# A change to a kernel

A Trainium2 kernel in Tile. Each change is traced through the code before it is run; then its result is given, and at the end why.

## The inputs

From the reference program:

~~~python
kernel_name = 'mk_conv_attn_hybrid_d4_conv_nhwc96_6cbbf9'
~~~

The reference program's inputs, by name, type and shape:

~~~text
x: float32 [4, 64, 64, 96]
L0_conv_W_in: float32 [384, 96]
L0_conv_conv_w: float32 [192, 192, 3, 3]
L0_conv_conv_b: float32 [192]
L0_conv_x_proj_w: float32 [38, 192]
L0_conv_dt_proj_w: float32 [192, 6]
L0_conv_dt_proj_b: float32 [192]
L0_conv_A_logs: float32 [192, 16]
L0_conv_Ds: float32 [192]
L0_conv_W_out: float32 [96, 192]
L1_conv_dw_kernel: float32 [3, 3, 1, 96]
L1_conv_dw_bias: float32 [96]
L1_conv_pw_kernel: float32 [1, 1, 96, 96]
L1_conv_pw_bias: float32 [96]
L1_conv_gamma: float32 [96]
L1_conv_beta: float32 [96]
L1_conv_moving_mean: float32 [96]
L1_conv_moving_var: float32 [96]
L2_attn_Wqkv: float32 [96, 288]
L2_attn_bqkv: float32 [288]
L2_attn_Wff: float32 [96, 96]
L2_attn_bff: float32 [96]
L2_ffn_W1: float32 [384, 96]
L2_ffn_b1: float32 [384]
L2_ffn_W2: float32 [96, 384]
L2_ffn_b2: float32 [96]
L3_attn_w1: float32 [192, 96]
L3_attn_bn1_gamma: float32 [192]
L3_attn_bn1_beta: float32 [192]
L3_attn_bn1_mean: float32 [192]
L3_attn_bn1_var: float32 [192]
L3_attn_r: float32 [192, 192]
L3_attn_i: float32 [192, 192]
L3_attn_rb: float32 [192]
L3_attn_ib: float32 [192]
L3_attn_w2: float32 [96, 192]
L3_attn_bn2_gamma: float32 [96]
L3_attn_bn2_beta: float32 [96]
L3_attn_bn2_mean: float32 [96]
L3_attn_bn2_var: float32 [96]
L3_ffn_W1: float32 [384, 96]
L3_ffn_b1: float32 [384]
L3_ffn_W2: float32 [96, 384]
L3_ffn_b2: float32 [96]
~~~

## The kernel

This version passes the check below.

~~~python
from contextlib import ExitStack
import numpy as np
import concourse.bass as bass
import concourse.tile as tile
from concourse import mybir
from concourse._compat import with_exitstack
F32 = mybir.dt.float32
F16 = mybir.dt.float16
F8 = mybir.dt.float8e5
AF = mybir.ActivationFunctionType
ALU = mybir.AluOpType
PSUM = bass.MemoryType.PSUM
DRAM = bass.MemoryType.DRAM
NB = 4
HW = 64
L = HW * HW
C = 96
DI = 192
NS = 16
NG = DI // 8
RK = 6
BLK = 512
NBLK = L // BLK
RPB = BLK // HW
HID = 384
N1 = 64
def conv_taps():
    return [(1, 1)] + [(y, x) for y in range(3) for x in range(3) if (y, x) != (1, 1)]
def tap_window(ky, kx, r0):
    dy, dx = ky - 1, kx - 1
    ra, rb = max(0, -dy - r0), min(RPB, HW - dy - r0)
    ca, cb = max(0, -dx), min(HW, HW - dx)
    return dy, dx, ra, rb, ca, cb
CH = 1024
NCH = L // CH
@with_exitstack
def layer0(ctx: ExitStack, tc: tile.TileContext, a: dict, x1):
    nc = tc.nc
    cp = ctx.enter_context(tc.tile_pool(name="a_const", bufs=1))
    big = ctx.enter_context(tc.tile_pool(name="a_big", bufs=1))
    wk = ctx.enter_context(tc.tile_pool(name="a_work", bufs=1))
    dr = ctx.enter_context(tc.tile_pool(name="a_dram", bufs=1, space=DRAM))
    ps = ctx.enter_context(tc.tile_pool(name="a_psum", bufs=1, space=PSUM))
    def const(name, shape, src):
        t = cp.tile(shape, F32, tag=name, name=name)
        nc.sync.dma_start(t, src)
        return t
    gavg = const("gavg", [C, C], a["gavg"])
    w_in = const("w_in", [C, 2 * DI], a["w_inT"])
    conv_w = const("conv_w", [C, 2, 9, DI], a["convT"])
    conv_b = const("conv_b", [C, 2], a["conv_b"])
    xproj = const("xproj", [C, 2, RK + 2 * NS], a["xprojT"])
    dt_w = const("dt_w", [RK, DI], a["dt_wT"])
    dt_b = const("dt_b", [C, 2], a["dt_b"])
    w_out = const("w_out", [C, 2, C], a["w_outT"])
    red = const("red", [128, 32], a["red"])
    d4 = const("d4", [C, 2], a["ds"])
    nega = const("nega", [128, NG], a["a_logs"])
    nc.vector.tensor_scalar(d4, d4, 4.0, None, ALU.mult)
    nc.scalar.activation(nega, nega, AF.Exp)
    one = cp.tile([C, 2], F32, tag="one", name="one")
    nc.vector.memset(one[:, 0:1], 1.0)
    nc.vector.memset(one[:, 1:2], -1.0)
    nc.vector.tensor_scalar(nega, nega, -1.0, None, ALU.mult)
    def dram(name, shape):
        return [dr.tile(shape, F32, tag=f"{name}{b}", name=f"{name}{b}") for b in range(NB)]
    delta_s = [dram("delta_s", [DI, L]), dram("deltaT_s", [DI, L])]
    du_s = [dram("du_s", [DI, L]), dram("duT_s", [DI, L])]
    bc_s = [dram("bc_s", [2 * NS, L]), dram("bcT_s", [2 * NS, L])]
    y_s = [dram("y_s", [DI, L]), dram("yT_s", [DI, L])]
    y2_s = dram("y2_s", [DI, L])
    ud_s = dram("ud_s", [DI, L])
    sz_s = dram("sz_s", [DI, L])
    def k2(name, shape=(C, BLK)):
        return wk.tile(list(shape), F32, tag="k2", name=name, bufs=11)
    def k10(name):
        return wk.tile([C, RPB + 2, HW], F32, tag="k10", name=name, bufs=2)
    def pre_psum(name, rows=C, cols=BLK):
        t = ps.tile([128, BLK], F32, tag="pre", name=name, bufs=3)
        return t[:rows, :cols]
    ordered = [False]
    def natural_exp():
        ins = nc.scalar.preload_act_table_set("natural_log_exp_and_others")
        if not ordered[0]:
            tc.keep_in_program_order(ins)
    def turn(src, dst):
        n = src.shape[0]
        yield "short"
        t = wk.tile([C, L], F32, tag="turn", name="turn")
        nc.sync.dma_start(t[:n, :], src)
        for q in range(NCH):
            yield "short"
            o = wk.tile([C, CH], F32, tag="turned", name="turned", bufs=2)
            w = CH // HW
            nc.scalar.copy(
                o[:n, :].rearrange("p (w h) -> p w h", h=HW),
                t[:n, :].rearrange("p (h w) -> p w h", w=HW)[:, q * w : (q + 1) * w, :],
            )
            nc.scalar.dma_start(dst[:, q * CH : (q + 1) * CH], o[:n, :])
    def pre(b):
        x = a["xT"][:, b * L : (b + 1) * L]
        stats = wk.tile([C, NBLK, 6], F32, tag="stats", name="stats")
        for i in range(0, NBLK, 2):
            yield "short"
            for k in (i, i + 1):
                xs = k2("xs")
                nc.sync.dma_start(xs, x[:, k * BLK : (k + 1) * BLK])
                nc.vector.bn_stats(stats[:, k, :], xs)
        yield "short"
        mv = wk.tile([C, 2], F32, tag="mv", name="mv")
        nc.vector.bn_aggr(mv, stats.rearrange("p a b -> p (a b)"))
        gn = wk.tile([C, 4], F32, tag="gn", name="gn", bufs=2)
        pm = pre_psum("pm", C, 1)
        nc.tensor.matmul(pm, lhsT=gavg, rhs=mv[:, 0:1], start=True, stop=True)
        yield "short"
        nc.vector.tensor_copy(gn[:, 2:3], pm)
        nc.vector.tensor_tensor(gn[:, 3:4], mv[:, 0:1], gn[:, 2:3], ALU.subtract)
        nc.vector.tensor_tensor(gn[:, 3:4], gn[:, 3:4], gn[:, 3:4], ALU.mult)
        nc.vector.tensor_tensor(gn[:, 3:4], gn[:, 3:4], mv[:, 1:2], ALU.add)
        pv = pre_psum("pv", C, 1)
        nc.tensor.matmul(pv, lhsT=gavg, rhs=gn[:, 3:4], start=True, stop=True)
        yield "short"
        nc.vector.tensor_scalar(gn[:, 3:4], pv, 1e-5, None, ALU.add)
        yield "long"
        nc.scalar.activation(gn[:, 3:4], gn[:, 3:4], AF.Sqrt)
        natural_exp()
        yield "short"
        nc.vector.reciprocal(gn[:, 0:1], gn[:, 3:4])
        nc.vector.tensor_tensor(gn[:, 1:2], gn[:, 2:3], gn[:, 0:1], ALU.mult)
        nc.vector.tensor_scalar(gn[:, 1:2], gn[:, 1:2], -1.0, None, ALU.mult)
        def rows_of(i):
            r0 = RPB * i
            return r0, max(r0 - 1, 0), min(r0 + RPB + 1, HW)
        def load_x(i):
            _, lo, hi = rows_of(i)
            xb = k10("xb")
            nc.sync.dma_start(
                xb[:, : hi - lo, :], x[:, lo * HW : hi * HW].rearrange("p (r w) -> p r w", w=HW)
            )
            return xb
        nxt = load_x(0)
        late = []
        for i in range(NBLK):
            r0, lo, hi = rows_of(i)
            n = hi - lo
            cols = slice(i * BLK, (i + 1) * BLK)
            def store(dst, src):
                late.append((dst, src))
            def flush():
                for dst, src in late:
                    nc.sync.dma_start(dst, src)
                late.clear()
            yield "short"
            flush()
            xb = nxt
            nc.scalar.activation(
                xb[:, :n, :], xb[:, :n, :], AF.Identity, scale=gn[:, 0:1], bias=gn[:, 1:2]
            )
            if i + 1 < NBLK:
                nxt = load_x(i + 1)
            xp = wk.tile([C, 2, RPB + 2, HW], F32, tag="xp", name="xp")
            parts = ((0, 5), (5, n))
            def project(c):
                ps_ = []
                for ra, rb in parts:
                    p = pre_psum("p_xp", C, (rb - ra) * HW)
                    nc.tensor.matmul(
                        p, lhsT=w_in[:, c * C : (c + 1) * C], rhs=xb[:, ra:rb, :],
                        start=True, stop=True,
                    )
                    ps_.append(p)
                return ps_
            def projected(c, ps_):
                for (ra, rb), p in zip(parts, ps_):
                    nc.scalar.copy(xp[:, c, ra:rb, :], p.rearrange("p (r w) -> p r w", w=HW))
            p0 = project(0)
            yield "short"
            projected(0, p0)
            p1 = project(1)
            yield "short"
            projected(1, p1)
            u = wk.tile([C, 2, BLK], F32, tag="u", name="u", bufs=2)
            def conv(oc):
                p = pre_psum("p_conv")
                pr = p.rearrange("p (r w) -> p r w", w=HW)
                todo = [(t, kc) for t in conv_taps() for kc in range(2)]
                for k, ((ky, kx), kc) in enumerate(todo):
                    dy, dx, ra, rb, ca, cb = tap_window(ky, kx, r0)
                    at = r0 + dy - lo
                    nc.tensor.matmul(
                        pr[:, ra:rb, ca:cb],
                        lhsT=conv_w[:, kc, ky * 3 + kx, oc * C : (oc + 1) * C],
                        rhs=xp[:, kc, at + ra : at + rb, ca + dx : cb + dx],
                        start=(k == 0), stop=(k == len(todo) - 1),
                    )
                return p
            def gate(c):
                p = pre_psum("p_z")
                nc.tensor.matmul(
                    p, lhsT=w_in[:, DI + c * C : DI + (c + 1) * C],
                    rhs=xb[:, r0 - lo : r0 - lo + RPB, :], start=True, stop=True,
                )
                return p
            pc = [conv(0)]
            yield "short"
            pc.append(conv(1))
            yield "short"
            pz = [gate(0)]
            yield "long"
            nc.scalar.activation(u[:, 0, :], pc[0], AF.Silu, bias=conv_b[:, 0:1])
            pz.append(gate(1))
            nc.scalar.activation(u[:, 1, :], pc[1], AF.Silu, bias=conv_b[:, 1:2])
            for c in range(2):
                sz = k2("sz")
                nc.scalar.activation(sz, pz[c], AF.Silu)
                nc.scalar.dma_start(sz_s[b][c * C : (c + 1) * C, cols], sz)
            natural_exp()
            yield "short"
            for c in range(2):
                ud = k2("ud")
                nc.scalar.mul(ud, u[:, c, :], d4[:, c : c + 1])
                nc.scalar.dma_start(ud_s[b][c * C : (c + 1) * C, cols], ud)
            px = pre_psum("p_xd", RK + 2 * NS)
            for c in range(2):
                nc.tensor.matmul(
                    px, lhsT=xproj[:, c, :], rhs=u[:, c, :], start=(c == 0), stop=(c == 1)
                )
            yield "short"
            xd = k2("xd", (RK + 2 * NS, BLK))
            nc.scalar.copy(xd, px)
            nc.scalar.dma_start(bc_s[0][b][:, cols], xd[RK : RK + 2 * NS, :])
            def step(c):
                p = pre_psum("p_dt")
                nc.tensor.matmul(
                    p, lhsT=dt_w[:, c * C : (c + 1) * C], rhs=xd[:RK, :], start=True, stop=True
                )
                return p
            def exponentials(c, p):
                e, r = k2("e"), k2("r")
                nc.scalar.activation(e, p, AF.Abs, bias=dt_b[:, c : c + 1])
                nc.scalar.activation(r, p, AF.Relu, bias=dt_b[:, c : c + 1])
                nc.scalar.activation(e, e, AF.Exp, scale=-1.0)
                return e, r
            def logarithms(e):
                w, lg = k2("w"), k2("lg")
                nc.scalar.activation(w, e, AF.Identity, bias=one[:, 0:1])
                nc.scalar.activation(lg, w, AF.Ln)
                nc.scalar.activation(w, w, AF.Identity, bias=one[:, 1:2])
                return w, lg
            def sums(c, e, r, w, lg):
                rows = slice(c * C, (c + 1) * C)
                nc.gpsimd.tensor_tensor(w, w, e, ALU.subtract)
                nc.gpsimd.tensor_tensor(r, r, lg, ALU.add)
                yield "short"
                nc.gpsimd.tensor_tensor(r, r, w, ALU.subtract)
                store(delta_s[0][b][rows, cols], r)
                du = k2("du")
                nc.gpsimd.tensor_tensor(du, r, u[:, c, :], ALU.mult)
                store(du_s[0][b][rows, cols], du)
            pd = step(0)
            yield "short"
            e0, r0_ = exponentials(0, pd)
            pd = step(1)
            yield "short"
            w0, lg0 = logarithms(e0)
            yield "short"
            e1, r1 = exponentials(1, pd)
            for k in sums(0, e0, r0_, w0, lg0):
                yield k
                flush()
                w1, lg1 = logarithms(e1)
            yield "short"
            flush()
            for k in sums(1, e1, r1, w1, lg1):
                yield k
        yield "short"
        flush()
    def turns(b):
        yield from turn(bc_s[0][b], bc_s[1][b])
        for c in range(2):
            rows = slice(c * C, (c + 1) * C)
            yield from turn(delta_s[0][b][rows, :], delta_s[1][b][rows, :])
            yield from turn(du_s[0][b][rows, :], du_s[1][b][rows, :])
    def turn_back(b):
        for c in range(2):
            rows = slice(c * C, (c + 1) * C)
            yield from turn(y_s[1][b][rows, :], y2_s[b][rows, :])
    def post(b):
        def load(i, c):
            rows, cols = slice(c * C, (c + 1) * C), slice(i * BLK, (i + 1) * BLK)
            ts = []
            for name, src in (("y_in", y_s[0]), ("u_in", ud_s), ("y2_in", y2_s), ("sz_in", sz_s)):
                t = k2(name)
                nc.sync.dma_start(t, src[b][rows, cols])
                ts.append(t)
            return ts
        yield "short"
        held = load(0, 0)
        for i in range(NBLK):
            cols = slice(i * BLK, (i + 1) * BLK)
            p = pre_psum("p_out")
            for c in range(2):
                yield "short"
                y, u, y2, sz = held
                if (i, c) != (NBLK - 1, 1):
                    held = load(i + c, 1 - c)
                nc.gpsimd.tensor_tensor(y, y, u, ALU.add)
                nc.gpsimd.tensor_tensor(y, y, y2, ALU.add)
                yield "short"
                nc.gpsimd.tensor_tensor(y, y, sz, ALU.mult)
                nc.tensor.matmul(p, lhsT=w_out[:, c, :], rhs=y, start=(c == 0), stop=(c == 1))
            xr = k2("xr")
            nc.sync.dma_start(xr, a["xT"][:, b * L + i * BLK : b * L + (i + 1) * BLK])
            yield "short"
            nc.vector.tensor_tensor(xr, p, xr, ALU.add)
            nc.scalar.activation(xr, xr, AF.Relu)
            nc.scalar.dma_start(x1[b][:, cols], xr)
    def chunk(q):
        return slice(q * CH, (q + 1) * CH)
    halves = [(b, o) for b in range(NB) for o in ((0, 1) if b < NB - 1 else (1, 0))]
    phases = [(b, g, o) for b, o in halves for g in range(NG)]
    N = len(phases)
    dls, Bs, Ss, reps, pys = {}, {}, {}, {}, {}
    def load_delta(n, q):
        if n < N:
            b, g, o = phases[n]
            t = dls[n, q] = big.tile([128, CH], F32, tag="dl", name="dl", bufs=6)
            nc.sync.dma_start(
                t, delta_s[o][b][g * 8 : g * 8 + 8, chunk(q)].unsqueeze(0).broadcast_to([NS, 8, CH])
            )
    def load_du(n, q):
        if n < N:
            b, g, o = phases[n]
            t = Bs[n, q] = big.tile([128, CH], F32, tag="B", name="B", bufs=8)
            nc.sync.dma_start(
                t, du_s[o][b][g * 8 : g * 8 + 8, chunk(q)].unsqueeze(0).broadcast_to([NS, 8, CH])
            )
    def load_rep(h, k, q):
        if h < len(halves):
            b, o = halves[h]
            t = reps[h, k, q] = big.tile([128, CH], F32, tag=f"rep{k}", name=f"rep{k}", bufs=NCH)
            nc.sync.dma_start(
                t,
                bc_s[o][b][k * NS : (k + 1) * NS, chunk(q)].unsqueeze(1).broadcast_to([NS, 8, CH]),
            )
    def times_b(n, q):
        if n < N:
            nc.gpsimd.tensor_tensor(Bs[n, q], Bs[n, q], reps[n // NG, 0, q], ALU.mult)
    def times_c(n, q):
        if n >= 0:
            nc.gpsimd.tensor_tensor(Ss[n, q], Ss[n, q], reps[n // NG, 1, q], ALU.mult)
    def decay(n, q):
        if n < N:
            pa = ps.tile([128, CH], F32, tag="pa", name="pa", bufs=2)
            g = phases[n][1]
            nc.scalar.activation(pa, dls[n, q], AF.Exp, scale=nega[:, g : g + 1])
            return pa
    def reduce(n, q):
        if n < 0:
            return
        if q % 2 == 1:
            pys[n, q // 2] = ps.tile([128, BLK], F32, tag="py", name="py")
        py = pys[n, q // 2]
        for k in range(2):
            at = 32 * (2 * (q % 2) + k)
            nc.tensor.matmul(
                py[at : at + 32, :], lhsT=red, rhs=Ss[n, q][:, k * BLK : (k + 1) * BLK],
                start=True, stop=True,
            )
    def result(n, half):
        if n < 0:
            return
        b, g, o = phases[n]
        ys = wk.tile([128, BLK], F32, tag="ys", name="ys", bufs=2)
        nc.scalar.copy(ys, pys.pop((n, half)))
        for j in range(4):
            i = 4 * half + j
            nc.scalar.dma_start(
                y_s[o][b][g * 8 : g * 8 + 8, i * BLK : (i + 1) * BLK], ys[32 * j : 32 * j + 8, :]
            )
    aside = []
    first = []
    def piece(long=True):
        while aside:
            if not first:
                first.append(next(aside[0], None))
            if first[0] == "long" and not long:
                return False
            if first.pop() is not None:
                first.append(next(aside[0], None))
                return True
            aside.pop(0)
        return False
    def surroundings(h):
        b, o = halves[h]
        if h % 2 == 0:
            if h == 0:
                yield from turns(0)
            if b > 0:
                yield from turn_back(b - 1)
                yield from post(b - 1)
            if b + 1 < NB:
                yield from pre(b + 1)
                yield from turns(b + 1)
        elif b + 1 == NB:
            yield from turn_back(b)
    for _ in pre(0):
        pass
    for q in range(NCH):
        load_rep(0, 0, q)
        load_du(0, q)
        load_delta(0, q)
        times_b(0, q)
    for q in range(NCH):
        load_rep(0, 1, q)
        load_du(1, q)
    with tc.manual_schedule():
        ordered[0] = True
        pa = decay(0, 0)
        last = {}
        for n in range(N + 1):
            h = n // NG
            end = n == N
            for q in range(NCH):
                if q == 0:
                    load_du(n + 1, 3) if n > 0 else None
                if q < 2:
                    load_delta(n + 1, q)
                if n % NG == 0 and n > 0 and q > 0:
                    load_rep(h, 1, q - 1)
                later = decay(n, q + 1) if q < 3 else decay(n, 2)
                if q == 0:
                    times_c(n - 1, 0)
                times_b(n + 1, q)
                if q == 0:
                    result(n - 1, 1)
                if q < 2:
                    reduce(n - 1, 1 - q)
                if q == 2:
                    result(n - 1, 0)
                if end:
                    continue
                s = Ss[n, q] = big.tile([128, CH], F32, tag="S", name="S", bufs=6)
                nc.vector.tensor_tensor_scan(
                    s, pa, Bs[n, q], Ss[n, q - 1][:, CH - 1 : CH] if q else 0.0, ALU.mult, ALU.add
                )
                if q < 3:
                    pa = later
                last[0] = later
            if end:
                break
            if n % NG == 0 and n > 0:
                load_rep(h, 1, 3)
            if n % NG == 1:
                aside.append(surroundings(h))
            for k, q in enumerate(reversed(range(NCH))):
                if k < 2:
                    load_delta(n + 1, 2 + k)
                if k > 0:
                    load_du(n + 2, k - 1)
                if n % NG == NG - 2:
                    load_rep(h + 1, 0, k)
                if k == 1:
                    pa, later = later, decay(n, 1)
                elif k == 2:
                    pa, later = later, decay(n, 0)
                elif k == 3:
                    pa, later = later, decay(n + 1, 0)
                R = Bs[n, q]
                nc.vector.tensor_tensor_scan(
                    R[:, ::-1], pa[:, ::-1], R[:, ::-1],
                    Bs[n, q + 1][:, 0:1] if k else 0.0, ALU.mult, ALU.add,
                )
                nc.vector.tensor_tensor(Ss[n, q], Ss[n, q], R, ALU.add)
                if k > 0:
                    times_c(n, q + 1)
                if k > 1:
                    reduce(n, q + 2)
                for _ in range(2 if k == 0 else 1):
                    piece(long=k == 0)
            pa = later
        while piece():
            pass
    ordered[0] = False
    for _ in post(NB - 1):
        pass
@with_exitstack
def layers123(ctx: ExitStack, tc: tile.TileContext, a: dict, x1, out):
    nc = tc.nc
    cp = ctx.enter_context(tc.tile_pool(name="b_const", bufs=1))
    big = ctx.enter_context(tc.tile_pool(name="b_big", bufs=2))
    setup = ExitStack()
    tmp = setup.enter_context(tc.tile_pool(name="b_setup", bufs=4))
    ps = ctx.enter_context(tc.tile_pool(name="b_psum", bufs=6, space=PSUM))
    def psum(name, rows=128, cols=BLK, tag="mm", bufs=6):
        return ps.tile([128, BLK], F32, tag=tag, name=name, bufs=bufs)[:rows, :cols]
    turn = [0]
    def evacuate(dst, src, relu=False):
        turn[0] ^= 1
        if turn[0]:
            nc.scalar.activation(dst, src, AF.Relu if relu else AF.Copy)
        elif relu:
            nc.vector.tensor_scalar(dst, src, 0.0, None, ALU.max)
        else:
            nc.vector.tensor_copy(dst, src)
    def const(name, shape, src):
        t = cp.tile(shape, F32, tag=name, name=name)
        nc.sync.dma_start(t, src)
        return t
    def scratch(name, shape):
        return tmp.tile(shape, F32, tag="w_tmp", name=name)
    ident = const("ident", [128, 128], a["ident"])
    mean_w = const("mean_w", [C, C], a["mean_w"])
    head_mask = const("head_mask", [C, C], a["head_mask"])
    dft1 = const("dft1", [128, 2, N1], a["dft1"])
    idft1 = const("idft1", [128, 2, N1], a["idft1"])
    def rsqrt(t, eps):
        nc.vector.tensor_scalar(t, t, eps, None, ALU.add)
        nc.scalar.activation(t, t, AF.Sqrt)
        nc.vector.reciprocal(t, t)
    pw = const("pw", [C, C], a["pw"])
    dw = const("dw", [C, 9], a["dw"])
    l1v = const("l1v", [C, 6], a["l1v"])
    taps = cp.tile([C, 9, C], F32, tag="taps", name="taps")
    for t in range(9):
        nc.vector.tensor_scalar(taps[:, t, :], pw, dw[:, t : t + 1], None, ALU.mult)
    l1s = cp.tile([C, 2], F32, tag="l1s", name="l1s")
    nc.vector.tensor_copy(l1s[:, 0:1], l1v[:, 5:6])
    rsqrt(l1s[:, 0:1], 1e-3)
    nc.vector.tensor_tensor(l1s[:, 0:1], l1s[:, 0:1], l1v[:, 2:3], ALU.mult)
    p = psum("p_dwb", C, 1)
    nc.tensor.matmul(p, lhsT=pw, rhs=l1v[:, 0:1], start=True, stop=True)
    nc.vector.tensor_tensor(l1s[:, 1:2], p, l1v[:, 1:2], ALU.add)
    nc.vector.tensor_tensor(l1s[:, 1:2], l1s[:, 1:2], l1v[:, 4:5], ALU.subtract)
    nc.vector.tensor_tensor(l1s[:, 1:2], l1s[:, 1:2], l1s[:, 0:1], ALU.mult)
    nc.vector.tensor_tensor(l1s[:, 1:2], l1s[:, 1:2], l1v[:, 3:4], ALU.add)
    wk_a = const("wk_a", [C + 1, C], a["wk_a"])
    wv_a = const("wv_a", [C + 1, C], a["wv_a"])
    wqT = const("wqT", [C, C], a["wqT"])
    bq = const("bq", [C, 1], a["bq"])
    wff = const("wff", [C, C], a["wff"])
    bff = const("bff", [C, 1], a["bff"])
    def quantised(name, shape, src):
        t = scratch(name + "_f", shape)
        nc.sync.dma_start(t, src)
        q = cp.tile(shape, F8, tag=name, name=name)
        nc.vector.tensor_copy(q, t, saturate=False)
        return q
    def ffn_weights(n):
        w1 = quantised(f"w1_{n}", [C, HID], a[f"{n}_W1T"])
        w2 = quantised(f"w2_{n}", [128, 3, C], a[f"{n}_W2T"])
        biases = []
        for k, shape in (("b1", [128, 3]), ("b2", [C, 1])):
            q = quantised(f"{k}q_{n}", shape, a[f"{n}_{k}"])
            t = cp.tile(shape, F32, tag=f"{k}_{n}", name=f"{k}_{n}")
            nc.vector.tensor_copy(t, q)
            biases.append(t)
        return w1, w2, *biases
    ffn2 = ffn_weights("L2")
    ffn3 = ffn_weights("L3")
    w1s = cp.tile([C + 1, DI], F32, tag="w1s", name="w1s")
    bn1 = {k: scratch(f"bn1_{k}", [C + 1, DI]) for k in ("gamma", "beta", "mean", "var")}
    for k, t in bn1.items():
        nc.sync.dma_start(t, a[f"bn1_{k}"].broadcast_to([C + 1, DI]))
    nc.sync.dma_start(w1s[0:C, :], a["w1T"])
    rsqrt(bn1["var"], 1e-5)
    nc.vector.tensor_tensor(bn1["gamma"], bn1["gamma"], bn1["var"], ALU.mult)
    nc.vector.tensor_tensor(w1s[0:C, :], w1s[0:C, :], bn1["gamma"][0:C, :], ALU.mult)
    nc.vector.tensor_tensor(bn1["mean"], bn1["mean"], bn1["gamma"], ALU.mult)
    nc.vector.tensor_tensor(bn1["beta"], bn1["beta"], bn1["mean"], ALU.subtract)
    nc.vector.tensor_copy(w1s[C : C + 1, :], bn1["beta"][C : C + 1, :])
    filt = cp.tile([128, DI], F32, tag="filt", name="filt")
    nc.sync.dma_start(filt[0:N1, :], a["rd"].broadcast_to([N1, DI]))
    nc.sync.dma_start(filt[N1:128, :], a["idg"].broadcast_to([N1, DI]))
    imp = cp.tile([128, DI], F32, tag="imp", name="imp")
    nc.vector.memset(imp, 0.0)
    nc.sync.dma_start(imp[0:1, :], a["rb"])
    nc.sync.dma_start(imp[N1 : N1 + 1, :], a["ib"])
    nc.vector.tensor_scalar(imp, imp, float(N1), None, ALU.mult)
    w2a = const("w2a", [128, C], a["w2T"][0:128, :])
    w2b = const("w2b", [N1, C], a["w2T"][128:DI, :])
    bn2 = const("bn2", [C, 4], a["bn2"])
    s2 = cp.tile([C, 2], F32, tag="s2", name="s2")
    nc.vector.tensor_copy(s2[:, 0:1], bn2[:, 3:4])
    rsqrt(s2[:, 0:1], 1e-5)
    nc.vector.tensor_tensor(s2[:, 0:1], s2[:, 0:1], bn2[:, 0:1], ALU.mult)
    nc.vector.tensor_tensor(s2[:, 1:2], bn2[:, 2:3], s2[:, 0:1], ALU.mult)
    nc.vector.tensor_tensor(s2[:, 1:2], bn2[:, 1:2], s2[:, 1:2], ALU.subtract)
    setup.close()
    wk = ctx.enter_context(tc.tile_pool(name="b_work", bufs=2))
    def blk(i):
        return slice(i * BLK, (i + 1) * BLK)
    def b16(name):
        return big.tile([128, L], F32, tag="b16", name=name, bufs=2)
    def layer1(b, t):
        x = b16("x1")
        for h in range(2):
            nc.sync.dma_start(x[:C, h * L // 2 : (h + 1) * L // 2], x1[b][:, h * L // 2 : (h + 1) * L // 2])
        x3 = x[:C, :].rearrange("p (r w) -> p r w", w=HW)
        for i in range(NBLK):
            r0 = i * RPB
            p = psum("p_l1", C)
            p3 = p.rearrange("p (r w) -> p r w", w=HW)
            for k, (ky, kx) in enumerate(conv_taps()):
                dy, dx, ra, rb, ca, cb = tap_window(ky, kx, r0)
                nc.tensor.matmul(
                    p3[:, ra:rb, ca:cb], lhsT=taps[:, ky * 3 + kx, :],
                    rhs=x3[:, r0 + dy + ra : r0 + dy + rb, ca + dx : cb + dx],
                    start=(k == 0), stop=(k == 8),
                )
            nc.scalar.activation(t[:, blk(i)], p, AF.Identity, scale=l1s[:, 0:1], bias=l1s[:, 1:2])
    def layernorm(t, dst):
        xc = dst if dst.dtype == F32 else b16("xc")[:C, :]
        for h in range(2):
            half = range(h * NBLK // 2, (h + 1) * NBLK // 2)
            pv = psum("p_var", 128, 16, tag="acc", bufs=2)
            for i in half:
                pm = psum("p_mean", C)
                nc.tensor.matmul(pm, lhsT=mean_w, rhs=t[:, blk(i)], start=True, stop=True)
                nc.vector.tensor_tensor(xc[:, blk(i)], t[:, blk(i)], pm, ALU.subtract)
                sq = wk.tile([C, BLK], F32, tag="sq", name="sq")
                nc.scalar.activation(sq, xc[:, blk(i)], AF.Square)
                for j in range(4):
                    k = (i - half[0]) * 4 + j
                    nc.tensor.matmul(
                        pv[:, k : k + 1], lhsT=sq[:, j * 128 : (j + 1) * 128],
                        rhs=mean_w[:, 0:1], start=True, stop=True,
                    )
            rs = wk.tile([128, 16], F32, tag="rs", name="rs")
            nc.vector.tensor_scalar(rs, pv, 1e-5, None, ALU.add)
            nc.scalar.activation(rs, rs, AF.Sqrt)
            nc.vector.reciprocal(rs, rs)
            for i in half:
                pr = psum("p_rstd", C)
                for j in range(4):
                    k = (i - half[0]) * 4 + j
                    nc.tensor.matmul(
                        pr[:, j * 128 : (j + 1) * 128],
                        lhsT=rs[:, k : k + 1].broadcast_to([128, C]), rhs=ident,
                        start=True, stop=True,
                    )
                if dst.dtype == F32:
                    nc.vector.tensor_tensor(dst[:, blk(i)], xc[:, blk(i)], pr, ALU.mult)
                else:
                    nc.vector.tensor_tensor(
                        dst[:, blk(i)], xc[:, blk(i)], pr, ALU.mult, saturate=False
                    )
    def attention(t):
        ln = b16("ln_a")[:C, :]
        layernorm(t, ln)
        pg = psum("p_gram", C + 1, C + 1, tag="acc", bufs=2)
        for i in range(NBLK):
            pt = psum("p_tok", 128, 4 * C).rearrange("p (j c) -> p j c", c=C)
            for j in range(4):
                at = i * BLK + j * 128
                nc.tensor.transpose(pt[:, j, :], ln[:, at : at + 128], ident[:C, :C])
            lt = wk.tile([128, 4, C + 1], F32, tag="lt", name="lt")
            nc.gpsimd.memset(lt[:, :, C : C + 1], 1.0)
            evacuate(lt[:, :, 0:C], pt)
            for j in range(4):
                nc.tensor.matmul(
                    pg, lhsT=lt[:, j, :], rhs=lt[:, j, :],
                    start=(i == 0 and j == 0), stop=(i == NBLK - 1 and j == 3),
                )
        def small(name, rows, cols=C):
            return wk.tile([rows, cols], F32, tag="at", name=name, bufs=4)
        def product(name, rows, lhsT, rhs):
            p = psum("p_" + name, rows, C)
            nc.tensor.matmul(p, lhsT=lhsT, rhs=rhs, start=True, stop=True)
            return p
        gram = small("gram", C + 1, C + 1)
        nc.vector.tensor_copy(gram, pg)
        gk = small("gk", C + 1)
        nc.vector.tensor_copy(gk, product("gk", C + 1, gram, wk_a))
        vk = small("vk", C)
        nc.vector.tensor_tensor(vk, product("vk", C, wv_a, gk), head_mask, ALU.mult)
        kvw = small("kvw", C)
        nc.vector.tensor_copy(kvw, product("kvw", C, vk, wff))
        m = small("m", C)
        nc.vector.tensor_copy(m, product("m", C, wqT, kvw))
        bias = wk.tile([C, 1], F32, tag="at_bias", name="at_bias")
        pb = psum("p_bias", C, 1)
        nc.tensor.matmul(pb, lhsT=kvw, rhs=bq, start=True, stop=True)
        nc.vector.tensor_tensor(bias, pb, bff, ALU.add)
        for i in range(NBLK):
            p = psum("p_att", C)
            nc.tensor.matmul(p, lhsT=m, rhs=ln[:, blk(i)], start=True, stop=True)
            nc.vector.scalar_tensor_tensor(
                t[:, blk(i)], p, bias, t[:, blk(i)], ALU.add, ALU.add
            )
    def feed_forward(t, weights, done=None):
        w1, w2, b1, b2 = weights
        q = wk.tile([C, L], F8, tag="q8", name="q8", bufs=1)
        layernorm(t, q)
        for i in range(NBLK):
            y = wk.tile([128, 3, BLK], F16, tag="y16", name="y16")
            for j in range(3):
                p = psum("p_f1")
                nc.tensor.matmul(
                    p, lhsT=w1[:, j * 128 : (j + 1) * 128], rhs=q[:, blk(i)],
                    start=True, stop=True,
                )
                nc.scalar.copy(y[:, j, :], p)
                nc.vector.tensor_scalar(y[:, j, :], y[:, j, :], b1[:, j : j + 1], None, ALU.add)
            h = wk.tile([128, 3, BLK], F8, tag="h8", name="h8")
            nc.vector.tensor_scalar(h, y, 0.0, None, ALU.max, saturate=False)
            p = psum("p_f2", C)
            for j in range(3):
                nc.tensor.matmul(
                    p, lhsT=w2[:, j, :], rhs=h[:, j, :], start=(j == 0), stop=(j == 2)
                )
            z = wk.tile([C, BLK], F16, tag="z16", name="z16")
            nc.scalar.copy(z, p)
            nc.vector.tensor_scalar(z, z, b2, None, ALU.add)
            nc.vector.tensor_tensor(t[:, blk(i)], t[:, blk(i)], z, ALU.add)
            if done is not None:
                done(i)
    def spectral(t):
        ln = b16("ln_s")
        nc.gpsimd.memset(ln[C : C + 1, :], 1.0)
        layernorm(t, ln[:C, :])
        ln3 = ln[: C + 1, :].rearrange("p (n1 n2) -> p n1 n2", n2=N1)
        zs = []
        for hc in range(3):
            hs = slice(hc * N1, (hc + 1) * N1)
            hb = big.tile([128, N1, N1], F32, tag="hb", name="hb", bufs=2)
            for n0 in range(0, N1, 8):
                p = psum("p_h").rearrange("p (n h) -> p n h", h=N1)
                for j in range(8):
                    for half in (0, N1):
                        nc.tensor.matmul(
                            p[half : half + N1, j, :], lhsT=ln3[:, :, n0 + j], rhs=w1s[:, hs],
                            start=True, stop=True,
                        )
                nc.vector.scalar_tensor_tensor(
                    hb[:, n0 : n0 + 8, :], p, 0.0,
                    filt[:, hs].unsqueeze(1).broadcast_to([128, 8, N1]), ALU.max, ALU.mult,
                )
            nc.vector.tensor_tensor(hb[:, 0, :], hb[:, 0, :], imp[:, hs], ALU.add)
            z = big.tile([128, N1, N1], F32, tag="z", name="z", bufs=3)
            for h0 in range(0, N1, 8):
                p = psum("p_dft1").rearrange("p (h k) -> p h k", k=N1)
                for j in range(8):
                    for ri in range(2):
                        nc.tensor.matmul(
                            p[ri * N1 : (ri + 1) * N1, j, :], lhsT=hb[:, :, h0 + j],
                            rhs=dft1[:, ri, :], start=True, stop=True,
                        )
                evacuate(z[:, :, h0 : h0 + 8], p.rearrange("p h k -> p k h"))
            zs.append(z)
        os_ = [
            big.tile([128, N1, C // 2], F32, tag="hb", name=f"o{k}", bufs=2) for k in range(2)
        ]
        for k0 in range(0, N1, 4):
            if k0 % 8 == 0:
                tw = wk.tile([128, 8, 128], F32, tag="tw", name="tw")
                nc.sync.dma_start(tw, a["dft2"][:, k0 : k0 + 8, :])
            pa = psum("p_dft2a").rearrange("p (k m) -> p k m", m=128)
            pb = psum("p_dft2b", N1).rearrange("p (k m) -> p k m", m=128)
            for j in range(4):
                for hc, dst in enumerate((pa[0:N1], pa[N1:128], pb)):
                    nc.tensor.matmul(
                        dst[:, j, :], lhsT=zs[hc][:, k0 + j, :], rhs=tw[:, k0 % 8 + j, :],
                        start=True, stop=True,
                    )
            ya = wk.tile([128, 4, 128], F32, tag="ya", name="ya")
            yb = wk.tile([N1, 4, 128], F32, tag="yb", name="yb")
            evacuate(ya, pa, relu=True)
            evacuate(yb, pb, relu=True)
            po = psum("p_o", 128, 4 * C).rearrange("p (k c) -> p k c", c=C)
            for j in range(4):
                nc.tensor.matmul(po[:, j, :], lhsT=ya[:, j, :], rhs=w2a, start=True, stop=False)
                nc.tensor.matmul(po[:, j, :], lhsT=yb[:, j, :], rhs=w2b, start=False, stop=True)
            for k in range(2):
                evacuate(os_[k][:, k0 : k0 + 4, :], po[:, :, k * C // 2 : (k + 1) * C // 2])
        vs = [big.tile([128, N1 // 2, C], F32, tag="z", name=f"v{k}", bufs=3) for k in range(2)]
        for c0 in range(0, C, 8):
            p = psum("p_idft1").rearrange("p (c n) -> p c n", n=N1)
            for j in range(8):
                c = c0 + j
                for ri in range(2):
                    nc.tensor.matmul(
                        p[ri * N1 : (ri + 1) * N1, j, :],
                        lhsT=os_[c // (C // 2)][:, :, c % (C // 2)],
                        rhs=idft1[:, ri, :], start=True, stop=True,
                    )
            for k in range(2):
                evacuate(
                    vs[k][:, :, c0 : c0 + 8],
                    p[:, :, k * N1 // 2 : (k + 1) * N1 // 2].rearrange("p c n -> p n c"),
                )
        t3 = t.rearrange("p (n1 n2) -> p n2 n1", n2=N1)
        for n0 in range(0, N1, 8):
            tw = wk.tile([128, 8, N1], F32, tag="itw", name="itw")
            nc.sync.dma_start(tw, a["idft2"][:, n0 : n0 + 8, :])
            p = psum("p_idft2", C).rearrange("p (n m) -> p n m", m=N1)
            for j in range(8):
                n = n0 + j
                nc.tensor.matmul(
                    p[:, j, :], lhsT=vs[n // (N1 // 2)][:, n % (N1 // 2), :], rhs=tw[:, j, :],
                    start=True, stop=True,
                )
            o = wk.tile([C, 8, N1], F32, tag="o_bn", name="o_bn")
            nc.scalar.activation(o, p, AF.Identity, scale=s2[:, 0:1], bias=s2[:, 1:2])
            nc.vector.tensor_tensor(
                t3[:, n0 : n0 + 8, :], t3[:, n0 : n0 + 8, :], o, ALU.add
            )
    for b in range(NB):
        t = big.tile([C, L], F32, tag="t", name="t", bufs=2)
        layer1(b, t)
        attention(t)
        feed_forward(t, ffn2)
        spectral(t)
        def store(i):
            nc.sync.dma_start(out[:, b * L + i * BLK : b * L + (i + 1) * BLK], t[:, blk(i)])
        feed_forward(t, ffn3, store)
def kernel_body(tc: tile.TileContext, a: dict, out):
    with tc.tile_pool(name="x1", bufs=1, space=DRAM) as dr:
        x1 = [dr.tile([C, L], F32, tag=f"x1_{b}", name=f"x1_{b}") for b in range(NB)]
        layer0(tc, a, x1)
        layers123(tc, a, x1, out)
def host_layout(i):
    f = lambda v: np.ascontiguousarray(v)
    cols = lambda v, n: f(v.reshape(n, -1).T)
    o = {}
    o["xT"] = f(i["x"].reshape(NB * L, C).T)
    o["w_inT"] = f(i["L0_conv_W_in"].T)
    w = i["L0_conv_conv_w"].reshape(DI, 2, C, 9)
    o["convT"] = f(w.transpose(2, 1, 3, 0))
    o["conv_b"] = cols(i["L0_conv_conv_b"], 2)
    o["xprojT"] = f(i["L0_conv_x_proj_w"].reshape(RK + 2 * NS, 2, C).transpose(2, 1, 0))
    o["dt_wT"] = f(i["L0_conv_dt_proj_w"].T)
    o["dt_b"] = cols(i["L0_conv_dt_proj_b"], 2)
    o["a_logs"] = f(i["L0_conv_A_logs"].reshape(NG, 8, NS).transpose(2, 1, 0).reshape(128, NG))
    o["ds"] = cols(i["L0_conv_Ds"], 2)
    o["w_outT"] = f(i["L0_conv_W_out"].reshape(C, 2, C).transpose(2, 1, 0))
    ch = np.arange(C) // 3
    o["gavg"] = (ch[:, None] == ch[None, :]).astype(np.float32) / np.float32(3)
    o["red"] = (np.arange(128)[:, None] % 8 == np.arange(32)[None, :]).astype(np.float32)
    o["ident"] = np.eye(128, dtype=np.float32)
    o["mean_w"] = np.full((C, C), 1.0 / C, np.float32)
    head = np.arange(C) // 16
    o["head_mask"] = (head[:, None] == head[None, :]).astype(np.float32) * np.float32(16**-0.5)
    o["pw"] = f(i["L1_conv_pw_kernel"].reshape(C, C))
    o["dw"] = f(i["L1_conv_dw_kernel"].reshape(9, C).T)
    o["l1v"] = f(
        np.stack(
            [i["L1_conv_" + k] for k in ("dw_bias", "pw_bias", "gamma", "beta", "moving_mean", "moving_var")],
            axis=1,
        )
    )
    w, v = i["L2_attn_Wqkv"], i["L2_attn_bqkv"]
    o["wk_a"] = f(np.concatenate([w[:, C : 2 * C], v[None, C : 2 * C]]))
    o["wv_a"] = f(np.concatenate([w[:, 2 * C :], v[None, 2 * C :]]))
    o["wqT"] = f(w[:, :C].T)
    o["bq"] = f(v[:C].reshape(C, 1))
    o["wff"] = f(i["L2_attn_Wff"])
    o["bff"] = f(i["L2_attn_bff"].reshape(C, 1))
    for n in ("L2", "L3"):
        o[f"{n}_W1T"] = f(i[f"{n}_ffn_W1"].T)
        o[f"{n}_W2T"] = f(i[f"{n}_ffn_W2"].reshape(C, 3, 128).transpose(2, 1, 0))
        o[f"{n}_b1"] = cols(i[f"{n}_ffn_b1"], 3)
        o[f"{n}_b2"] = f(i[f"{n}_ffn_b2"].reshape(C, 1))
    for k in ("gamma", "beta", "mean", "var"):
        o[f"bn1_{k}"] = f(i[f"L3_attn_bn1_{k}"].reshape(1, DI))
    o["w1T"] = f(i["L3_attn_w1"].T)
    o["rd"] = f(np.diagonal(i["L3_attn_r"]).reshape(1, DI))
    o["idg"] = f(np.diagonal(i["L3_attn_i"]).reshape(1, DI))
    o["rb"] = f(i["L3_attn_rb"].reshape(1, DI))
    o["ib"] = f(i["L3_attn_ib"].reshape(1, DI))
    o["w2T"] = f(i["L3_attn_w2"].T)
    o["bn2"] = f(np.stack([i["L3_attn_bn2_" + k] for k in ("gamma", "beta", "mean", "var")], axis=1))
    n = np.arange(N1)
    turn = lambda k: np.exp(2j * np.pi * (k % L) / L)
    def pairs(m, axis):
        return f(
            np.concatenate(
                [np.concatenate([m.real, m.imag], axis), np.concatenate([-m.imag, m.real], axis)]
            ).astype(np.float32)
        )
    e = turn(L // N1 * n[:, None] * n[None, :])
    o["dft1"] = pairs(e.conj()[:, None, :], 1)
    o["idft1"] = pairs(e[:, None, :], 1)
    m = turn(n[:, None, None] * (n[None, :, None] + N1 * n[None, None, :])) / N1
    o["dft2"] = pairs(m.conj(), 2)
    m = turn(n[:, None, None] * (N1 * n[None, None, :] + n[None, :, None])) / N1
    o["idft2"] = f(np.concatenate([m.real, -m.imag]).astype(np.float32))
    return o
def kernel(**inputs):
    import concourse.bacc as bacc
    from concourse.bass_utils import run_bass_kernel_spmd
    nc = bacc.Bacc("TRN2", target_bir_lowering=False, num_devices=1)
    arrays, args = {}, {}
    for name, v in host_layout({k: np.asarray(v) for k, v in inputs.items()}).items():
        arrays[f"in_{name}"] = v
        args[name] = nc.dram_tensor(
            f"in_{name}", v.shape, mybir.dt.from_np(v.dtype), kind="ExternalInput"
        ).ap()
    out = nc.dram_tensor("out_0", (C, NB * L), F32, kind="ExternalOutput").ap()
    with tile.TileContext(nc) as tc:
        kernel_body(tc, args, out)
    r = run_bass_kernel_spmd(nc, [arrays], core_ids=[0])
    return np.ascontiguousarray(np.asarray(r.results[0]["out_0"]).T).reshape(NB, HW, HW, C)
~~~

## The check

Each version is built for the chip and then run in the instruction-level simulator with its race detector on. The run must end, and the outputs must be finite and agree with the reference within bounds. A version can fail by a data race, a semaphore race, a deadlock, NaN or inf, wrong values, a read of memory that it has not written, or a refusal by the build. The simulator fills memory that was never written with NaN and refuses most reads of bytes that still belong to an earlier tile. Tile gives a tile its slot at its first write; tiles of one tag take their slots in the order in which the code first writes them, while other ready work may be reordered; a deadlock over slots is found when the kernel is built.

## Change 1, to the kernel above

~~~diff
--- before.py
+++ after.py
@@ -100,12 +100,14 @@
     def pre(b):
         x = a["xT"][:, b * L : (b + 1) * L]
         stats = wk.tile([C, NBLK, 6], F32, tag="stats", name="stats")
-        for i in range(0, NBLK, 2):
-            yield "short"
-            for k in (i, i + 1):
-                xs = k2("xs")
-                nc.sync.dma_start(xs, x[:, k * BLK : (k + 1) * BLK])
-                nc.vector.bn_stats(stats[:, k, :], xs)
+        held = []
+        for i in range(NBLK + 2):
+            yield "short"
+            if i >= 2:
+                nc.vector.bn_stats(stats[:, i - 2, :], held[i - 2])
+            if i < NBLK:
+                held.append(k2("xs"))
+                nc.sync.dma_start(held[i], x[:, i * BLK : (i + 1) * BLK])
         yield "short"
         mv = wk.tile([C, 2], F32, tag="mv", name="mv")
         nc.vector.bn_aggr(mv, stats.rearrange("p a b -> p (a b)"))
@@ -182,9 +184,12 @@
             u = wk.tile([C, 2, BLK], F32, tag="u", name="u", bufs=2)
             def conv(oc):
                 p = pre_psum("p_conv")
+                pc.append(p)
                 pr = p.rearrange("p (r w) -> p r w", w=HW)
                 todo = [(t, kc) for t in conv_taps() for kc in range(2)]
                 for k, ((ky, kx), kc) in enumerate(todo):
+                    if k % 3 == 0:
+                        yield "matmul"
                     dy, dx, ra, rb, ca, cb = tap_window(ky, kx, r0)
                     at = r0 + dy - lo
                     nc.tensor.matmul(
@@ -193,7 +198,6 @@
                         rhs=xp[:, kc, at + ra : at + rb, ca + dx : cb + dx],
                         start=(k == 0), stop=(k == len(todo) - 1),
                     )
-                return p
             def gate(c):
                 p = pre_psum("p_z")
                 nc.tensor.matmul(
@@ -201,10 +205,10 @@
                     rhs=xb[:, r0 - lo : r0 - lo + RPB, :], start=True, stop=True,
                 )
                 return p
-            pc = [conv(0)]
-            yield "short"
-            pc.append(conv(1))
-            yield "short"
+            pc = []
+            yield from conv(0)
+            yield from conv(1)
+            yield "matmul"
             pz = [gate(0)]
             yield "long"
             nc.scalar.activation(u[:, 0, :], pc[0], AF.Silu, bias=conv_b[:, 0:1])
@@ -320,7 +324,7 @@
     halves = [(b, o) for b in range(NB) for o in ((0, 1) if b < NB - 1 else (1, 0))]
     phases = [(b, g, o) for b, o in halves for g in range(NG)]
     N = len(phases)
-    dls, Bs, Ss, reps, pys = {}, {}, {}, {}, {}
+    dls, Bs, Ss, reps, pys, yss = {}, {}, {}, {}, {}, {}
     def load_delta(n, q):
         if n < N:
             b, g, o = phases[n]
@@ -368,23 +372,26 @@
                 start=True, stop=True,
             )
     def result(n, half):
+        if n >= 0:
+            ys = yss[n, half] = wk.tile([128, BLK], F32, tag="ys", name="ys", bufs=2)
+            nc.scalar.copy(ys, pys.pop((n, half)))
+    def store_result(n, half):
         if n < 0:
             return
         b, g, o = phases[n]
-        ys = wk.tile([128, BLK], F32, tag="ys", name="ys", bufs=2)
-        nc.scalar.copy(ys, pys.pop((n, half)))
+        ys = yss.pop((n, half))
         for j in range(4):
             i = 4 * half + j
-            nc.scalar.dma_start(
+            nc.sync.dma_start(
                 y_s[o][b][g * 8 : g * 8 + 8, i * BLK : (i + 1) * BLK], ys[32 * j : 32 * j + 8, :]
             )
     aside = []
     first = []
-    def piece(long=True):
+    def piece(kinds=("matmul", "short", "long")):
         while aside:
             if not first:
                 first.append(next(aside[0], None))
-            if first[0] == "long" and not long:
+            if first[0] is not None and first[0] not in kinds:
                 return False
             if first.pop() is not None:
                 first.append(next(aside[0], None))
@@ -417,7 +424,6 @@
     with tc.manual_schedule():
         ordered[0] = True
         pa = decay(0, 0)
-        last = {}
         for n in range(N + 1):
             h = n // NG
             end = n == N
@@ -434,6 +440,10 @@
                 times_b(n + 1, q)
                 if q == 0:
                     result(n - 1, 1)
+                if q == 1:
+                    store_result(n - 1, 1)
+                if q == 3:
+                    store_result(n - 1, 0)
                 if q < 2:
                     reduce(n - 1, 1 - q)
                 if q == 2:
@@ -446,7 +456,7 @@
                 )
                 if q < 3:
                     pa = later
-                last[0] = later
+                piece(("matmul",))
             if end:
                 break
             if n % NG == 0 and n > 0:
@@ -466,18 +476,20 @@
                     pa, later = later, decay(n, 0)
                 elif k == 3:
                     pa, later = later, decay(n + 1, 0)
-                R = Bs[n, q]
                 nc.vector.tensor_tensor_scan(
-                    R[:, ::-1], pa[:, ::-1], R[:, ::-1],
-                    Bs[n, q + 1][:, 0:1] if k else 0.0, ALU.mult, ALU.add,
-                )
-                nc.vector.tensor_tensor(Ss[n, q], Ss[n, q], R, ALU.add)
+                    pa[:, ::-1], pa[:, ::-1], Bs[n, q][:, ::-1],
+                    edge if k else 0.0, ALU.mult, ALU.add,
+                )
+                if k < 3:
+                    edge = wk.tile([128, 1], F32, tag="edge", name="edge", bufs=2)
+                    nc.vector.tensor_copy(edge, pa[:, 0:1])
+                nc.vector.tensor_tensor(Ss[n, q], Ss[n, q], pa, ALU.add)
                 if k > 0:
                     times_c(n, q + 1)
                 if k > 1:
                     reduce(n, q + 2)
                 for _ in range(2 if k == 0 else 1):
-                    piece(long=k == 0)
+                    piece(("matmul", "short", "long")[: 3 if k == 0 else 2])
             pa = later
         while piece():
             pass
~~~

### Trace

1. The diff, hunk by hunk.
 - `pre`, statistics: 10 pieces instead of 4; `xs` (tag `k2`, 11 slots) is read two pieces after its DMA.
 - `conv`: becomes a generator that yields "matmul" at k = 0, 3, 6, 9, 12, 15; PSUM tag `pre` (3 slots); `pc` is filled inside.
 - Caller: two "short" yields are replaced by 12 + 1 "matmul" yields.
 - `result` is split; `store_result` goes on the sync queue; `yss` holds `ys` (2 slots).
 - `piece` takes a tuple of kinds; `last` is removed.
 - Forward loop: `store_result` at q = 1 and 3, and `piece(("matmul",))` once per q.
 - Backward loop: the scan writes `pa` (PSUM) in place of `Bs`; new `edge` [128,1], 2 slots; the add reads `pa`.

2. Statistics. At trip i the code reads `held[i - 2]`, then loads `held[i]`. i=0 and 1 only load, i=2 reads block 0, i=9 reads block 7. At most three `xs` are live of 11 slots, and all 8 columns of `stats` are written before `bn_aggr`. The access is sound; the piece count grows by 6.

3. Convolution. Does `pc.append(p)` run before `pc` exists? The body starts at `yield from conv(0)`, after `pc = []`. The group stays open across other TensorE work, namely `reduce` into `py`. Banks: `pre` 3, `pa` 2 tiles of 4096 bytes = 4, `py` 1, total 8. The Trainium skill's PSUM page limits a `first_mm` clear to the bank written, so `reduce` leaves the `p_conv` bits alone. Fourth `pre` tile: `gate(1)` comes after the Silu that reads `pc[0]`, so a slot comes free. Closed.

4. Backward scan. The operands are `pa` (PSUM, fp32) and `Bs` (SBUF): one PSUM tensor input, within the PSUM page's limit. In place, input and output share the same reversed pattern. The next decay, at k=1, reuses the slot of the k=0 `pa` only after `nc.vector.tensor_tensor(Ss[n, q], Ss[n, q], pa, ALU.add)`. Forward q=3 reads `pa` = decay(n,3) before it is overwritten, and k=0 has q=3, so the decays match. `edge` is written for k<3 and read at k+1; two slots suffice. Closed.

5. `ys`. `result(n-1,1)` at q=0 is stored at q=1, and `result(n-1,0)` at q=2 is stored at q=3; the calls precede `if end: continue`, so n=N drains too. Phase 47's last store comes at n=48, q=3, before `surroundings(2)` starts at n=49 and reads `y_s[1][0]`. Closed.

6. Pieces against deadlines. Do the aside generators still finish before their DRAM outputs are loaded? Slots per phase are four forward ones, F, for "matmul" only, then backward B0a, B0b (any kind), B1, B2, B3 (not "long"). Each `piece` consumes one yield. `turn` has 1+4=5 yields, `turns` 25, `turn_back` 10, `post` 1+8·5=41.

7. Yields per block of `pre`: three short (flush, `projected(0)`, `projected(1)`), 13 matmul, one long, then eight short: `ud`, `xd`, `exponentials(0, pd)`, `logarithms(e0)`, the one before `sums(0, ...)`, one inside it, one after it, one inside `sums(1, ...)`. With long at B0a of phase p, 11 shorts fill p (4), p+1 (5), p+2 (2). Matmuls take B1–B3 of p+2 (3), F of p+3 (7), B of p+3 (12), first F of p+4 (13). The next long is at B0a of p+4, so a block takes 4 phases.

8. The same count on the earlier code: 13 shorts between longs fill 4+5+4, so a block took 3 phases. For `surroundings(2)` from n=49: 51 yields end at 59 B0a, statistics at 59 B3, the sqrt "long" at 61, the first block "long" at 63, the eighth at 84, `pre` done at 85 B3, `turns(2)` in 86–90. Adding 48 puts `turns(3)` in 134–138, ahead of n=142. The method therefore agrees with the passing version.

9. Changed code, h=0 from n=1: `turns(0)` in 1–5; statistics start at 6 and end at 7; three shorts at 8; sqrt "long" at 9; first block "long" at 11 (three shorts at 9 B1–B3, nine matmuls at 10, four at 11). The eighth "long" is at 39, `pre(1)` ends at 40 B3, and `turns(1)` takes 41–45. First loads for batch 1 are at n=46, so this just closes.

10. h=2 from n=49: 51 yields end at 59 B0a; ten statistics yields end at 61 B0a; three shorts end at 61 B2; sqrt "long" at 62; first block "long" at 64; eighth at 92; then 4 shorts in 92, and 4 plus the final flush in 93. Half 4 is (2,0) and reads `bc_s[0][2]`, `du_s[0][2]`, `delta_s[0][2]` from n=94. Those are written by 93 B3. `turns(2)` takes 94–98, before half 5's loads at n=118. Closes.

11. h=4, b=2. It is appended at n=97, but `aside` is served in order and `turns(2)` occupies 97 and 98, so it starts at n=99. Its content is `turn_back(1)`, `post(1)`, `pre(3)`, `turns(3)`. With the offsets of step 10 (+50): sqrt "long" 112, first block "long" 114, eighth 142, `pre(3)` done at 143 B3, `turns(3)` from 144 B0a.

12. Who reads `turns(3)`' output, and when? `halves` for b=3 is `((0, 1) if b < NB - 1 else (1, 0))`, so half 6 is (3,1), the transposed one. At n=142, 142 % 24 = 22 = NG-2, so `load_rep(h + 1, 0, k)` with h=5 reads `bc_s[1][3]`. Its only writer is `turn(bc_s[0][3], bc_s[1][3])`, which is issued from phase 144 on. `load_du(144, k-1)` at n=142 and `load_delta(144, q)` at n=143 likewise read `du_s[1][3]` and `delta_s[1][3]` before any write.

13. Could Tile turn this around? Its dependencies follow the order of the traced accesses. A read traced before the only write gets no edge from that write; the write comes later as a write after a read. Nothing else fills those DRAM tiles. Even without the two-phase carry-over of step 11, `turns(3)` would start at 142 B0a, still behind that phase's k=0 load.

14. Ranking. Fixed by the Python trace on every schedule: DRAM tiles `bcT_s3`, `duT_s3` and `deltaT_s3` are loaded before being written. NaN in the scans would only be its consequence. The PSUM scan, the split convolution and the delayed stores close. The forecast is a read of memory never written, first at n=142.

Verdict before the run: it reads memory that it has not written, or goes out of bounds (chance of passing: 4 in 100).

### Result

The version produced NaN or inf.

~~~text
NonfiniteError: bcT_s3_126 has 131072 nan elements, 100%
~~~

## Trying a fix

Step 12 names the fault: the load of `bcT_s3` at n=142 precedes its write. The 131072 NaN elements are those of the load's `[NS, 8, CH]` pattern, 16·8·1024. The 13 "matmul" yields cost four phases per block; seven fit three. Coarser yields in `conv` keep every other part.

~~~diff
--- before.py
+++ after.py
@@ -189,5 +189,5 @@
                 todo = [(t, kc) for t in conv_taps() for kc in range(2)]
                 for k, ((ky, kx), kc) in enumerate(todo):
-                    if k % 3 == 0:
+                    if k % 6 == 0:
                         yield "matmul"
                     dy, dx, ra, rb, ca, cb = tap_window(ky, kx, r0)
~~~

Eleven shorts end at B0b of p+2. Seven matmul yields fill B1–B3 and the four forward slots of p+3, so the next long comes three phases on. For `surroundings(2)` `pre` ends at 86 and `turns(2)` at 91; forty-eight phases later `turns(3)` fills 135–139, before 142. Slot counts stay unchanged. The remaining risk is a hidden fault in the PSUM scan, `edge` or the moved stores, which the trace finds sound. Chance of passing: 88 in 100.

The patched version passed the check.

The pass confirms that six matmuls per yield bring `turns(3)` ahead of its loads. It does not test the recounted phases 135–139 or the other hunks singly, and the patched version was not run on a chip. The patch cures the order of write and load. It gives up part of the fine split: `conv` now issues six matmuls per yield, in three pieces instead of six.

## Why change 1 failed

The rule comes from the code: a load issued in the trace before the only write cannot receive that write's data. Before the change a block took 3 phases, and `turns(3)` came in 134–138, ahead of the loads at n=142. A chip would be harmed: it would load whatever the DRAM held and compute with it.

The trace in hindsight. The forecast was right in its cause, a load of `bc_s[1][3]` before any write; the run reports it as NaN in that DRAM tile, not as a refused read. Steps 7, 11 and 12 decided it. The "just closes" of step 9 sets `turns(1)` against the wrong deadline: the loads at n=46 are for half (1,0) and need only `pre(1)`, done at 40, while the output of `turns(1)` is first loaded at n=70. The result settles that all the load read of the tile was NaN; that the tile was wholly unwritten then follows from the code. That the `duT_s3` and `deltaT_s3` loads were also early follows from the code; the message does not name them. Step 14 named no second fault, and the patched version showed none.

To carry over. When a change adds yields to work that is consumed one yield per slot, count the phases to the last producer against the first load of its output, in the last batch as well, where a backlog from an earlier generator and the reversed half order tighten the deadline.
